# A change to a kernel

A Trainium2 kernel in raw Bass. Each change is traced through the code before it is run; then its result is given, and at the end why.

## The inputs

The reference program's inputs, by name, type and shape:

~~~text
x: float32 [625, 512]
src: int32 [20625]
dst: int32 [20625]
edge_type_4: int32 [20625]
edge_weight: float32 [20625]
L0_gnn_W_self: float32 [512, 512]
L0_gnn_b_self: float32 [512]
L0_gnn_W_rel: float32 [4, 512, 512]
L0_gnn_b_rel: float32 [4, 512]
L0_gnn_ln1_g: float32 [512]
L0_gnn_ln1_b: float32 [512]
L0_gnn_ln2_g: float32 [512]
L0_gnn_ln2_b: float32 [512]
L0_gnn_W_ffn1: float32 [512, 1024]
L0_gnn_b_ffn1: float32 [1024]
L0_gnn_W_ffn2: float32 [1024, 512]
L0_gnn_b_ffn2: float32 [512]
~~~

## The kernel

This version passes the check below. Parts that the changes do not touch are left out, as marked.

~~~python
from contextlib import ExitStack
import concourse.bass as bass
from concourse import mybir
F32 = mybir.dt.float32
F32R = mybir.dt.float32r
F16 = mybir.dt.float16
I32 = mybir.dt.int32
ALU = mybir.AluOpType
ACT = mybir.ActivationFunctionType
AX = mybir.AxisListType
P = 128
LO_SCALE = 4096.0
EPS = 1e-5
def gnn_layer(nc, x, src, dst, etype, ew, W_self, b_self, W_rel, b_rel, ln1_g, ln1_b, ln2_g, ln2_b,
              W1, b1, W2, b2, out):
    N, D = x.shape
    E = src.shape[0]
    R = W_rel.shape[0]
    F = W1.shape[1]
    KD = D // P
    KF = F // P
    NT = -(-N // P)
    NP = NT * P
    ROWS = [min(P, N - c * P) for c in range(NT)]
    EK = N // 5
    ET = E // EK
    EG = 3
    EP = ET // EG
    BW = 16
    BC = BW * R
    NB = NP // BW
    HB = 4
    HC = HB * BC
    HD = HB * BW
    NQ = NB // HB
    SL = 6
    RATE = round(EK * N / E)
    LAG, LEAD = 7, 6
    WINDOW = [(max(0, RATE * j - LAG), min(BW, RATE * j + LEAD)) for j in range(SL)]
    WD = max(hi - lo for lo, hi in WINDOW)
    W0 = [min(lo, BW - WD) for lo, _ in WINDOW]
    WK = WD * R
    RING = 2 * SL
    LATE = 2 * HB
    assert EK * ET == E and EG * EP == ET and R * EK <= 512
    UC = 1024
    EARLY = 3
    FG = [(0, 3 * P), (3 * P, NP - 3 * P)]
    base = nc.sbuf_base + (-nc.sbuf_base) % 64
    def sb(name, shape, dt, kb):
        return nc.alloc_sbuf_tensor_at(name, shape, dt, offset=base + int(kb * 1024))
# ... lines 52 to 55 left out
    x1T_hi = sb("x1T_hi", [P, KD, NP], F32R, 64)
    x1T_lo = sb("x1T_lo", [P, KD, NP], F32R, 74)
    onehot = sb("onehot", [P, RING, NP], F16, 84)
    wkey = sb("wkey", [P, RING, 2 * WK], F16, 99)
    gkey = sb("gkey", [P, 2 * HC], F16, 99)
    keq = sb("keq", [P, 2, SL, WK], F16, 202.25)
    iota_win = sb("iota_win", [P, SL, WK], F16, 203.5)
    AT_hi = sb("AT_hi", [P, 2, NT, HC], F32R, 102)
    AT_lo = sb("AT_lo", [P, 2, NT, HC], F32R, 112)
    A32 = sb("A32", [P, NT, HC], F32, 122)
    G_hi = sb("G_hi", [P, KD, R, P], F32R, 127)
    G_lo = sb("G_lo", [P, KD, R, P], F32R, 135)
    h32 = sb("h32", [P, NT, D], F32, 127)
    hT = [sb("hT0", [P, 2, KD, P], F32R, 56), sb("hT1", [P, 2, KD, P], F32R, 137)]
    h_hi = sb("h_hi", [P, NT, D], F32R, 143)
    h_lo = sb("h_lo", [P, NT, D], F32R, 153)
    x1 = sb("x1", [P, NT, D], F32, 163)
    bself_bc = sb("bself_bc", [P, D], F32, 173)
    g1_bc = sb("g1_bc", [P, D], F32, 175)
    b1_bc = sb("b1_bc", [P, D], F32, 177)
    stage = sb("stage", [P, 3, UC], F32, 179)
    onehot_3 = sb("onehot_3", [P, SL, NP], F16, 179)
    wkey_3 = sb("wkey_3", [P, SL, 2 * WK], F16, 186.5)
    fields = sb("fields", [P, 4, ET + SL], F32, 191)
    iota_src = sb("iota_src", [P, NP], F16, 193.75)
    zeros = sb("zeros", [P, 64], F16, 195.125)
    ident = sb("ident", [P, P], F32, 195.25)
    ones = sb("ones", [P, P], F32, 195.75)
    key_off = sb("key_off", [P, NB, 4], F32, 196.25)
    SB = 3
    slot = sb("slot", [P, SB, 4, SL], F32, 196.875)
    select = sb("select", [P, R, R], F32, 195)
    A_sum = sb("A_sum", [P, HC], F32, 197.25)
    brel_sb = sb("brel_sb", [R, D], F32, 198.25)
    tbuf = sb("tbuf", [P, D], F32, 200.25)
    D4 = sb("D4", [R, P], F32, 204.25)
    small = sb("small", [P, 160], F32, 204.75)
    away = sb("away", [P, NP], F16, 205.5)
    f_i32 = sb("f_i32", [P, NB + 8], I32, 206.75)
    raw = sb("raw", [EP, 4, EG * EK], I32, 102)
    TF = sb("TF", [EP, 4, EG * EK], F32, 108)
    w16 = sb("w16", [EP, EG * EK], F16, 114)
    iota_blk = sb("iota_blk", [P, NB], F32, 115)
    ind = sb("ind", [EP, EG, NB], F32, 115.25)
    ov = sb("ov", [EP, EG, NB], F32, 116)
    uu = sb("uu", [EP, EG, NB], F32, 116.5)
    from_min = sb("from_min", [EP, EG, NB], F32, 117)
    from_max = sb("from_max", [EP, EG, NB], F32, 117.5)
    miss = sb("miss", [EP, 3, EG, NB], F32, 118.25)
    fcol = sb("fcol", [P, NB], F32, 118)
    W1_hi = sb("W1_hi", [P, KD, F], F32R, 84)
    W1_lo = sb("W1_lo", [P, KD, F], F32R, 102)
    W2_hi = sb("W2_hi", [P, KF, D], F32R, 143)
    W2_lo = sb("W2_lo", [P, KF, D], F32R, 127)
    u_hi = sb("u_hi", [P, KF, NP], F32R, 0)
    u_lo = sb("u_lo", [P, KF, NP], F32R, 20)
    u32 = sb("u32", [P, 2, 3 * P], F32, 40)
    x_again = sb("x_again", [P, NT, D], F32, 44)
    g2_bc = sb("g2_bc", [P, D], F32, 54)
    b2_bc = sb("b2_bc", [P, D], F32, 56)
# ... lines 116 to 140 left out
    psA = nc.alloc_psum_tensor("psA", [P, NT, 512], F32)
    psG = nc.alloc_psum_tensor("psG", [P, 2, 512], F32)
    psX = nc.alloc_psum_tensor("psX", [P, 512], F32)
    ctx = ExitStack()
    with ctx:
        def sem(name):
            return ctx.enter_context(nc.semaphore(name))
# ... lines 148 to 173 left out
        h_his = sem("h_his")
        h_los = sem("h_los")
        h_bs = sem("h_bs")
        w_hi = sem("w_hi")
        w_lo = sem("w_lo")
        w_lo_dve = sem("w_lo_dve")
        hT_ps = sem("hT_ps")
        hT_a = sem("hT_a")
        hT_b = sem("hT_b")
        self_ps = sem("self_ps")
        turned = sem("turned")
        xpad = sem("xpad")
        self_ev = sem("self_ev")
        gath = sem("gath")
        oh_act = sem("oh_act")
        away_in = sem("away_in")
        keq_in = sem("keq_in")
        blk_in = sem("blk_in")
        blk_used = sem("blk_used")
        gen_in = sem("gen_in")
        gen_m = sem("gen_m")
        gen_used = sem("gen_used")
        A_ps = sem("A_ps")
        A_lo_ev = sem("A_lo_ev")
        A_ev = sem("A_ev")
        AT_a = sem("AT_a")
        AT_b = sem("AT_b")
        A_s = sem("A_s")
        G_ps = sem("G_ps")
        G_a = sem("G_a")
        G_b = sem("G_b")
        D_ps = sem("D_ps")
        D_ev = sem("D_ev")
        deg_ps = sem("deg_ps")
        deg_m = sem("deg_m")
        deg_ev = sem("deg_ev")
        W_ps = sem("W_ps")
        t_out = sem("t_out")
        ln1_s = sem("ln1_s")
        ln1_v = sem("ln1_v")
        ln1_r = sem("ln1_r")
        ln1_n = sem("ln1_n")
        xhat_in = sem("xhat_in")
        x1_in = sem("x1_in")
        xT_ps = sem("xT_ps")
        xT_a = sem("xT_a")
        xT_b = sem("xT_b")
        U_ps = sem("U_ps")
        U_g = sem("U_g")
        U_a = sem("U_a")
        U_b = sem("U_b")
        x1b = sem("x1b")
        Y_ps = sem("Y_ps")
        ln2_v = sem("ln2_v")
        ln2_r = sem("ln2_r")
# ... lines 229 to 239 left out
        U_SELF, U_REL = 2, 2 + 2 * R
        for k in range(KD):
            units.append((W1[k * P:(k + 1) * P, :], W1_hi[:, k, :], W1_lo[:, k, :]))
        U_W1 = U_REL + KD
        for k in range(0, KF, 2):
            units.append((W2.rearrange("(k p) n -> p k n", p=P)[:, k:k + 2, :],
                          W2_hi[:, k:k + 2, :], W2_lo[:, k:k + 2, :]))
        NU = len(units)
        def stage_view(u):
            v = stage[:, u % 3, :]
            return v if U_REL <= u < U_W1 else v.rearrange("p (k n) -> p k n", k=2)
        def ring(b):
            i = b % 2 if b < LATE else (b - LATE) % 3
            if i == 2:
                return onehot_3[:, :, :], wkey_3[:, :, :]
            return onehot[:, i * SL:(i + 1) * SL, :], wkey[:, i * SL:(i + 1) * SL, :]
        def ring_free(eng, b):
            if b >= LATE + 3:
                eng.wait_ge(blk_used, b - 2)
            elif b == LATE + 2:
                eng.wait_ge(*split(U_REL - 1))
                eng.wait_ge(*split(U_REL - 2))
                eng.wait_ge(*split(1))
            elif b >= 2:
                eng.wait_ge(blk_used, b - 1)
        LAST_3 = max(b for b in range(LATE, NB) if (b - LATE) % 3 == 2)
        DVE_UNITS = [1] + list(range(U_REL, U_W1))
        POOL_UNITS = [u for u in range(NU) if u not in DVE_UNITS]
        def split(u):
            if u in DVE_UNITS:
                return w_lo_dve, DVE_UNITS.index(u) + 1
            return w_lo, POOL_UNITS.index(u) + 1
        def f32(ap):
            return ap.bitcast(F32)
        def G_banks(q):
            return (psG if q < NQ - 1 else psA[:, 0:2, :])[:, :, :].rearrange("p b (k n) -> p (b k) n", k=2)
        def U_bank(i):
            return psA[:, (i + 2) % NT, :]
        def self_bank(c):
            return [psX[:, :], psG[:, 1, :]][c % 2]
        def ybank(c):
            return [psG[:, 0, :], psG[:, 1, :], psX[:, :]][c % 3]
        def low_part(eng, u):
            eng.wait_ge(w_hi, u + 1)
            done = split(u)[0]
            eng.tensor_tensor(units[u][2], stage_view(u), f32(units[u][1]), ALU.subtract).then_inc(done, 1)
        def ln1_pool(c):
            g, pool, m = nc.gpsimd, nc.gpsimd, ROWS[c]
            pool.wait_ge(ln1_v, c + 1)
            g.tensor_scalar(ve1[0:m], mv1[0:m, 1:2], EPS, None, ALU.add).then_inc(ln1_s, 1)
            pool.wait_ge(ln1_s, 2 * c + 1)
            g.tensor_tensor(rs1[0:m], ve1[0:m], mhalf[0:m, 0:1], ALU.pow).then_inc(ln1_r, 1)
            pool.wait_ge(xhat_in, c + 1)
            g.tensor_tensor(tbuf[0:m, :], tbuf[0:m, :], g1_bc[0:m, :], ALU.mult).then_inc(ln1_s, 1)
            pool.wait_ge(ln1_s, 2 * c + 2)
            g.tensor_tensor(x1[0:m, c, :], tbuf[0:m, :], b1_bc[0:m, :], ALU.add).then_inc(x1_in, 1)
        def ln1_act(c):
            a, m = nc.scalar, ROWS[c]
            a.wait_ge(ln1_n, c + 1)
            a.activation(tbuf[0:m, :], tbuf[0:m, :], ACT.Identity, scale=rs1[0:m], bias=nm1[0:m]).then_inc(xhat_in, 1)
        def turn_act(c):
            a, m = nc.scalar, ROWS[c]
            a.wait_ge(xT_ps, c + 1)
            a.copy(x1T_hi[:, :, c * P:c * P + m],
                   psX[:, :].rearrange("p (k m) -> p k m", k=KD)[:, :, 0:m]).then_inc(xT_a, 1)
        @block.sync
        def _(sp):
            sp.dma_start(raw[:, 1, :], dst.rearrange("(p e) -> p e", p=EP)).then_inc(dst_in, 16)
            sp.dma_start(raw[:, 2, :], etype.rearrange("(p e) -> p e", p=EP)).then_inc(edges_in, 16)
            for c in range(NT):
                sp.dma_start(h32[0:ROWS[c], c, :], x[c * P:c * P + ROWS[c], :]).then_inc(x_in[c], 16)
            for u in range(NU):
                if u == 3:
                    for buf, vec in ((bself_bc, b_self), (g1_bc, ln1_g), (b1_bc, ln1_b)):
                        row = vec.rearrange("(a d) -> a d", a=1)
                        sp.dma_start(buf[:, :], row.broadcast_to([P, D])).then_inc(consts_in, 16)
                    sp.dma_start(brel_sb[:, :], b_rel).then_inc(consts_in, 16)
                    with nc.allow_non_contiguous_dma("bias by partition"):
                        sp.dma_start(bf1, b1.rearrange("(f p) -> p f", p=P)).then_inc(consts_in, 16)
                if u >= 3:
                    sp.wait_ge(*split(u - 3))
                if u == U_REL:
                    sp.wait_ge(blk_used, LAST_3 + 1)
                sp.dma_start(stage_view(u), units[u][0]).then_inc(stage_in[u % 3], 16)
            sp.wait_ge(W_ps, NT)
            for c in range(NT):
                sp.dma_start(x_again[0:ROWS[c], c, :], x[c * P:c * P + ROWS[c], :]).then_inc(late_in, 16)
            for buf, v in ((g2_bc, ln2_g), (b2_bc, ln2_b), (bf2_bc, b2)):
                sp.dma_start(buf[:, :], v.rearrange("(a d) -> a d", a=1).broadcast_to([P, D])).then_inc(late_in, 16)
            for c in range(NT):
                sp.wait_ge(y_out, c + 1)
                sp.dma_start(out[c * P:c * P + ROWS[c], :], ybuf[0:ROWS[c], c % 2, :]).then_inc(out_done[c % 2], 16)
            for i in range(2):
                sp.wait_ge(out_done[i], 16 * len(range(i, NT, 2)))
        @block.gpsimd
        def _(pool):
            chain = [0]
            def link(ins):
                chain[0] += 1
                ins.then_inc(pchain, 1)
                pool.wait_ge(pchain, chain[0])
            g = nc.gpsimd
            g.iota(iota_blk[:, :], [[BW, NB]], base=0, channel_multiplier=0, allow_small_or_imprecise_dtypes=True)
            g.iota(negt, [[-1, EG]], base=0, channel_multiplier=-EG, allow_small_or_imprecise_dtypes=True)
            g.memset(mhalf, -0.5)
            g.memset(ones[:, :], 1.0).then_inc(blk_iotas, 1)
            g.iota(iota_src[:, :], [[1, NP]], base=0, channel_multiplier=0, allow_small_or_imprecise_dtypes=True)
            for j in range(SL):
                g.iota(iota_win[:, j, :], [[1, WK]], base=W0[j] * R, channel_multiplier=0,
                       allow_small_or_imprecise_dtypes=True)
            link(g.memset(key_off[:, :, :], 0.0))
            g.iota(key_off[:, :, 1], [[BC, NB]], base=0, channel_multiplier=0, allow_small_or_imprecise_dtypes=True)
            link(g.memset(ident[:, :], 0.0))
            g.affine_select(out=ident[:, :], in_=ident[:, :], compare_op=ALU.not_equal, fill=1.0, base=0,
                            pattern=[[-1, P]], channel_multiplier=1)
            link(g.memset(select[:, :, :], 0.0))
            for r in range(R):
                g.memset(select[:, r, r:r + 1], 1.0)
            g.memset(zeros[:, :], 0.0).then_inc(iotas, 1)
            pool.wait_ge(xstat, 1)
            link(g.tensor_scalar(var_e, mv[:, :, 1], EPS, None, ALU.add))
            g.tensor_tensor(rstd, var_e, mhalf, ALU.pow).then_inc(xrstd, 1)
            low_part(pool, 0)
            pool.wait_ge(consts_in, 16 * 5)
            for c in range(NT):
                m = ROWS[c]
                pool.wait_ge(h_act, c + 1)
                g.tensor_tensor(x1[0:m, c, :], h32[0:m, c, :], bself_bc[0:m, :], ALU.add).then_inc(h_bs, 1)
            for c in range(NT):
                m = ROWS[c]
                pool.wait_ge(h_his, c + 1)
                g.tensor_tensor(h_lo[0:m, c, :], h32[0:m, c, :], f32(h_hi[0:m, c, :]), ALU.subtract).then_inc(h_los, 1)
            def sum_A(q):
                pool.wait_ge(A_ev, q + 1)
                if q >= 1:
                    pool.wait_ge(D_ps, q)
                link(g.tensor_tensor(A_sum[:, :], A32[:, 0, :], A32[:, 1, :], ALU.add))
                for s in range(2, NT):
                    i = g.tensor_tensor(A_sum[:, :], A_sum[:, :], A32[:, s, :], ALU.add)
                    if s < NT - 1:
                        link(i)
                i.then_inc(A_s, 1)
            for u in range(U_SELF, U_REL):
                if u == U_REL - 3:
                    sum_A(0)
                if u == U_REL - 2:
                    pool.wait_ge(self_ps, NT)
                low_part(pool, u)
            for q in range(1, NQ):
                sum_A(q)
                if q % 2 == 0:
                    ln1_pool(q // 2 - 1)
            ln1_pool(NT - 1)
            pool.wait_ge(W_ps, NT)
            for u in range(U_W1, NU):
                low_part(pool, u)
            pool.wait_ge(late_in, 16 * (NT + 3))
            for c in range(NT):
                m = ROWS[c]
                pool.wait_ge(xT_ps, c + 1)
                g.tensor_tensor(x_again[0:m, c, :], x_again[0:m, c, :], b2_bc[0:m, :], ALU.add)
                g.tensor_tensor(x1[0:m, c, :], x1[0:m, c, :], bf2_bc[0:m, :], ALU.add).then_inc(x1b, 1)
            for c in range(NT):
                m, b = ROWS[c], c % 2
                pool.wait_ge(ln2_v, c + 1)
                link(g.tensor_scalar(ve2[0:m, b:b + 1], mv2[0:m, b, 1:2], EPS, None, ALU.add))
                g.tensor_tensor(rs2[0:m, b:b + 1], ve2[0:m, b:b + 1], mhalf[0:m, 0:1], ALU.pow).then_inc(ln2_r, 1)
        @block.scalar
        def _(act):
            a = nc.scalar
            act.dma_start(raw[:, 3, :], ew.bitcast(I32).rearrange("(p e) -> p e", p=EP)).then_inc(edges_in, 16)
            act.dma_start(raw[:, 0, :], src.rearrange("(p e) -> p e", p=EP)).then_inc(edges_in, 16)
            def high_part(u):
                act.wait_ge(stage_in[u % 3], 16 * (u // 3 + 1))
                if u == U_REL:
                    act.wait_ge(blk_used, NB)
                if u == U_W1:
                    act.wait_ge(G_ps, 2 * NQ)
                a.copy(units[u][1], stage_view(u)).then_inc(w_hi, 1)
            act.wait_ge(blk_iotas, 1)
            a.activation(nm1, ones[:, 0:1], ACT.Relu).then_inc(table_in, 1)
            act.wait_ge(edges_in, 16 * 3)
            a.copy(w16[:, :], raw[:, 3, :].bitcast(F32)).then_inc(w_high_in, 1)
            act.wait_ge(w_high_in, 1)
            a.copy(TF[:, 2, :], w16[:, :]).then_inc(w_high_in, 1)
            a.copy(TF[:, 0, :], raw[:, 0, :]).then_inc(srcs, 1)
            high_part(0)
            high_part(1)
            act.wait_ge(xnmr, 1)
            def h_of(c):
                m = ROWS[c]
                a.activation(h32[0:m, c, :], h32[0:m, c, :], ACT.Relu, scale=rstd[0:m, c:c + 1],
                             bias=nmr[0:m, c:c + 1]).then_inc(h_act, 1)
            def h_high(c):
                a.copy(h_hi[0:ROWS[c], c, :], h32[0:ROWS[c], c, :]).then_inc(h_his, 1)
            def hT_high(c):
                m = ROWS[c]
                act.wait_ge(hT_ps, c + 1)
                if c >= 2:
                    act.wait_ge(self_ps, c - 1)
                a.copy(hT[c % 2][:, 0, :, 0:m],
                       psG[:, 0, :].rearrange("p (k m) -> p k m", k=KD)[:, :, 0:m]).then_inc(hT_a, 1)
            def onehot_last(b):
                act.wait_ge(gath, b + 1)
                if b == 0:
                    act.wait_ge(iotas, 1)
                ring_free(act, b)
                if b >= 1:
                    act.wait_ge(oh_act, b)
                a.activation(away[0:EK, :], iota_src[0:EK, :], ACT.Abs, scale=-1.0,
                             bias=slot[0:EK, b % SB, 0, SL - 1:SL]).then_inc(away_in, 1)
                act.wait_ge(away_in, b + 1)
                a.activation(ring(b)[0][0:EK, SL - 1, :], away[0:EK, :], ACT.Relu, scale=-1.0,
                             bias=ones[0:EK, 0:1]).then_inc(oh_act, 1)
            h_of(0)
            h_of(1)
            hT_high(0)
            for c in range(2, NT):
                h_of(c)
            hT_high(1)
            onehot_last(0)
            onehot_last(1)
            high_part(U_SELF)
            act.wait_ge(h_act, NT)
            for c in range(NT):
                h_high(c)
            for c in range(2, NT):
                hT_high(c)
                onehot_last(c)
                if c < HB:
                    high_part(U_SELF + c - 1)
            def A_low_weights(q):
                act.wait_ge(A_ps, q + 1)
                if q >= 1:
                    act.wait_ge(A_s, q)
                    act.wait_ge(AT_b, q)
                a.mul(A32[:, :, :], psA[:, :, HC:2 * HC], 1.0 / LO_SCALE).then_inc(A_lo_ev, 1)
            def A_high(q):
                act.wait_ge(A_ev, q + 1)
                if q >= 2:
                    act.wait_ge(G_ps, 2 * (q - 1))
                a.copy(AT_hi[:, q % 2, :, :], A32[:, :, :]).then_inc(AT_a, 1)
            def G_high(q, banks):
                act.wait_ge(G_ps, 2 * q + banks[-1] + 1)
                if q == 0:
                    act.wait_ge(h_bs, NT)
                    act.wait_ge(h_los, NT)
                    act.wait_ge(self_ps, NT)
                if q % 2 == 0 and q >= 2:
                    act.wait_ge(W_ps, q // 2)
                h, k0, k1 = q % 2, 2 * banks[0], 2 * banks[-1] + 2
                a.copy(G_hi[:, k0:k1, :, h * HD:(h + 1) * HD],
                       G_banks(q)[:, k0:k1, :].rearrange("p k (d r) -> p k r d", r=R)).then_inc(G_a, len(banks))
            A_low_weights(0)
            onehot_last(HB + 1)
            A_high(0)
            high_part(U_SELF + NT - 2)
            for u in range(U_SELF + NT - 1, U_REL):
                high_part(u)
                if u < U_SELF + NT + 1:
                    onehot_last(u - (U_SELF + NT - 1) + HB + 2)
            for q in range(NQ):
                b, after, more = HB * (q + 2), q + 1 < NQ, q + 2 < NQ
                if q % 2 == 0:
                    if more:
# ... lines 505 to 514 left out
                    else:
                        for u in range(U_REL, U_REL + KD - 1):
                            high_part(u)
                else:
# ... lines 519 to 529 left out
                if q % 2 == 1 and after:
                    ln1_act(q // 2)
            for u in range(U_REL + KD - 1, NU - 1):
                high_part(u)
            ln1_act(NT - 1)
            i = 0
            for g0, n in FG:
                for f in range(KF):
                    if i == NT:
                        turn_act(NT - 1)
                    act.wait_ge(U_ps, i + 1)
                    if i >= 2:
                        act.wait_ge(U_b, i - 1)
                    a.activation(u32[:, i % 2, 0:n], U_bank(i)[:, 0:n], ACT.Gelu,
                                 bias=bf1[:, f:f + 1]).then_inc(U_g, 1)
# ... lines 545 to 548 left out
        def _(dve):
            v = nc.vector
            chain = [0]
            def link(ins):
                chain[0] += 1
                ins.then_inc(dchain, 1)
                dve.wait_ge(dchain, chain[0])
            def firsts(q):
                return [dve.value_load(f_i32[0:1, HB * q + i:HB * q + i + 1], min_val=0, max_val=ET)
                        for i in range(HB)]
# ... lines 559 to 566 left out
            dve.wait_ge(fcnt, 1)
            v.tensor_copy(f_i32[:, 0:NB], psX[:, 0:NB]).then_inc(first_in, 1)
            v.tensor_copy(fcol[:, :], psX[:, 0:NB]).then_inc(first_in, 1)
            v.memset(fields[:, :, ET:ET + SL], -1.0)
            def row_stats(c):
                dve.wait_ge(x_in[c], 16)
                return v.bn_stats(stats[0:ROWS[c], c, :], h32[0:ROWS[c], c, :])
            dve.wait_ge(edges_in, 16 * 3)
            v.scalar_tensor_tensor(out=TF[:, 1, :], in0=raw[:, 1, :], scalar=float(R), in1=raw[:, 2, :],
                                   op0=ALU.mult, op1=ALU.add)
            row_stats(0)
            dve.wait_ge(w_high_in, 2)
            link(v.tensor_tensor(TF[:, 3, :], raw[:, 3, :].bitcast(F32), TF[:, 2, :], ALU.subtract))
            v.tensor_scalar(TF[:, 3, :], TF[:, 3, :], LO_SCALE, None, ALU.mult).then_inc(efields, 1)
            for c in range(1, NT):
                i = row_stats(c)
            dve.wait_ge(first_in, 1)
            r = firsts(0)
            link(i)
            for c in range(NT):
                i = v.bn_aggr(mv[0:ROWS[c], c, :], stats[0:ROWS[c], c, :])
            i.then_inc(xstat, 1)
            link(v.tensor_reduce(dmin, dst_t, AX.X, ALU.min))
            v.tensor_tensor(from_max[:, :, :], blk3, dmax3, ALU.subtract)
            link(v.tensor_tensor(from_min[:, :, :], blk3, dmin.unsqueeze(2).broadcast_to([EP, EG, NB]), ALU.subtract))
            link(v.scalar_tensor_tensor(out=ov[:, :, :], in0=from_min[:, :, :], scalar=float(-BW), in1=ind[:, :, :],
                                        op0=ALU.is_gt, op1=ALU.is_gt))
            v.tensor_scalar(from_max[:, :, :], from_max[:, :, :], float(1 - BW), None, ALU.max)
            v.tensor_scalar(from_min[:, :, :], from_min[:, :, :], 0.0, None, ALU.min)
            dve.wait_ge(xrstd, 1)
            v.scalar_tensor_tensor(out=nmr, in0=mv[:, :, 0], scalar=-1.0, in1=rstd, op0=ALU.mult,
                                   op1=ALU.mult).then_inc(xnmr, 1)
            def pick(b, first):
                if b >= SB:
                    dve.wait_ge(oh_act, b - SB + 1)
                off = key_off[0:EK, b, :].unsqueeze(2).broadcast_to([EK, 4, SL])
                v.tensor_tensor(slot[0:EK, b % SB, :, :], fields[0:EK, :, bass.ds(first, SL)], off,
                                ALU.subtract).then_inc(gath, 1)
            def build(b):
                dve.wait_ge(gath, b + 1)
                f = slot[0:EK, b % SB, :, :]
                v.tensor_tensor(keq[0:EK, b % 2, :, :], iota_win[0:EK, :, :],
                                f[:, 1, :].unsqueeze(2).broadcast_to([EK, SL, WK]), ALU.is_equal).then_inc(keq_in, 1)
                ring_free(dve, b)
                if (b + 1) % HB:
                    pick(b + 1, r[(b + 1) % HB])
                oh, wk = ring(b)
                for j in range(SL - 1):
                    v.tensor_scalar(oh[0:EK, j, :], iota_src[0:EK, :], f[:, 0, j:j + 1], None, ALU.is_equal)
                dve.wait_ge(keq_in, b + 1)
                v.tensor_tensor(wk[0:EK, :, :].rearrange("e s (h n) -> e s h n", h=2),
                                keq[0:EK, b % 2, :, :].unsqueeze(2).broadcast_to([EK, SL, 2, WK]),
                                f[:, 2:4, :].rearrange("e h s -> e s h").unsqueeze(3).broadcast_to([EK, SL, 2, WK]),
                                ALU.mult).then_inc(blk_in, 1)
            def low_A(q):
                dve.wait_ge(AT_a, q + 1)
                if q >= 2:
                    dve.wait_ge(G_ps, 2 * (q - 1))
                v.tensor_tensor(AT_lo[:, q % 2, :, :], A32[:, :, :], f32(AT_hi[:, q % 2, :, :]),
                                ALU.subtract).then_inc(AT_b, 1)
            def evac_A(q):
                dve.wait_ge(A_lo_ev, q + 1)
                v.tensor_tensor(A32[:, :, :], psA[:, :, 0:HC], A32[:, :, :], ALU.add).then_inc(A_ev, 1)
            def evac_G(q, banks):
                h, k0, k1 = q % 2, 2 * banks[0], 2 * banks[-1] + 2
                dve.wait_ge(G_a, 2 * q + banks[-1] + 1)
                v.tensor_tensor(G_lo[:, k0:k1, :, h * HD:(h + 1) * HD],
                                G_banks(q)[:, k0:k1, :].rearrange("p k (d r) -> p k r d", r=R),
                                f32(G_hi[:, k0:k1, :, h * HD:(h + 1) * HD]), ALU.subtract).then_inc(G_b, len(banks))
            def evac_D(q):
                h = q % 2
                dve.wait_ge(D_ps, q + 1)
                if q % 2 == 0 and q >= 2:
                    dve.wait_ge(W_ps, q // 2)
                v.tensor_copy(D4[:, h * HD:(h + 1) * HD], psX[0:R, 0:HD]).then_inc(D_ev, 1)
            def inv_deg(c):
                m = ROWS[c]
                dve.wait_ge(deg_ps, c + 1)
                v.tensor_scalar(rdeg[0:m, c:c + 1], psG[0:m, 0, 0:1], 1.0, None, ALU.max).then_inc(deg_m, 1)
                dve.wait_ge(deg_m, c + 1)
                v.reciprocal(rdeg[0:m, c:c + 1], rdeg[0:m, c:c + 1]).then_inc(deg_ev, 1)
            def ln1_a(c):
                m = ROWS[c]
                dve.wait_ge(W_ps, c + 1)
                dve.wait_ge(deg_ev, c + 1)
                if c >= 1:
                    dve.wait_ge(x1_in, c)
                v.scalar_tensor_tensor(out=tbuf[0:m, :], in0=psX[0:m, :], scalar=rdeg[0:m, c:c + 1],
                                       in1=x1[0:m, c, :], op0=ALU.mult, op1=ALU.add).then_inc(t_out, 1)
                dve.wait_ge(t_out, 2 * c + 1)
                v.bn_stats(st1[0:m], tbuf[0:m, :]).then_inc(t_out, 1)
                dve.wait_ge(t_out, 2 * c + 2)
                v.bn_aggr(mv1[0:m], st1[0:m]).then_inc(ln1_v, 1)
            def ln1_b(c):
                m = ROWS[c]
                dve.wait_ge(ln1_r, c + 1)
                v.scalar_tensor_tensor(out=nm1[0:m], in0=mv1[0:m, 0:1], scalar=-1.0, in1=rs1[0:m],
                                       op0=ALU.mult, op1=ALU.mult).then_inc(ln1_n, 1)
            def turn_low(c):
                m = ROWS[c]
                dve.wait_ge(xT_a, c + 1)
                v.tensor_tensor(x1T_lo[:, :, c * P:c * P + m],
                                psX[:, :].rearrange("p (k m) -> p k m", k=KD)[:, :, 0:m],
                                f32(x1T_hi[:, :, c * P:c * P + m]), ALU.subtract).then_inc(xT_b, 1)
            def general(q):
                with dve.If(flag > 0):
                    dve.wait_ge(blk_used, HB * (q + 1))
                    with dve.Fori(0, ET) as t:
                        v.tensor_copy(gslot[0:EK, :], fields[0:EK, :, bass.ds(t, 1)].squeeze(2)).then_inc(gen_m, 1)
                        dve.wait_ge(gen_m, t * 2 + (q * ET * 2 + 1))
                        v.tensor_scalar(gslot[0:EK, 1:2], gslot[0:EK, 1:2], float(q * HC), None,
                                        ALU.subtract).then_inc(gen_m, 1)
                        dve.wait_ge(gen_m, t * 2 + (q * ET * 2 + 2))
                        v.tensor_scalar(onehot[0:EK, 0, :], iota_src[0:EK, :], gslot[0:EK, 0:1], None, ALU.is_equal)
                        for part in range(2):
                            i = v.tensor_scalar(gkey[0:EK, part * HC:(part + 1) * HC], iota_src[0:EK, 0:HC],
                                                gslot[0:EK, 1:2], gslot[0:EK, 2 + part:3 + part],
                                                ALU.is_equal, ALU.mult)
                        i.then_inc(gen_in, 1)
                        dve.wait_ge(gen_used, t + (q * ET + 1))
            def self_low(c):
                m = ROWS[c]
                dve.wait_ge(hT_a, c + 1)
                v.tensor_tensor(hT[c % 2][:, 1, :, 0:m], psG[:, 0, :].rearrange("p (k m) -> p k m", k=KD)[:, :, 0:m],
                                f32(hT[c % 2][:, 0, :, 0:m]), ALU.subtract).then_inc(hT_b, 1)
            def self_add(c):
                m = ROWS[c]
                dve.wait_ge(self_ps, c + 1)
                dve.wait_ge(h_bs, c + 1)
                v.tensor_tensor(x1[0:m, c, :], self_bank(c)[0:m], x1[0:m, c, :], ALU.add).then_inc(self_ev, 1)
            dve.wait_ge(eT, 1)
            for b in range(2):
# ... lines 699 to 702 left out
            dve.wait_ge(first_in, 2)
            link(v.tensor_tensor(uu[:, :, :], fcol[0:EP, :].unsqueeze(1).broadcast_to([EP, EG, NB]),
                                 negt.unsqueeze(2).broadcast_to([EP, EG, NB]), ALU.add))
            v.scalar_tensor_tensor(out=miss[:, 0, :, :], in0=uu[:, :, :], scalar=0.5, in1=ov[:, :, :],
                                   op0=ALU.is_gt, op1=ALU.mult)
            v.scalar_tensor_tensor(out=from_max[:, :, :], in0=uu[:, :, :], scalar=float(RATE), in1=from_max[:, :, :],
                                   op0=ALU.mult, op1=ALU.subtract)
            link(v.scalar_tensor_tensor(out=from_min[:, :, :], in0=uu[:, :, :], scalar=float(-RATE),
                                        in1=from_min[:, :, :], op0=ALU.mult, op1=ALU.add))
            v.scalar_tensor_tensor(out=miss[:, 1, :, :], in0=from_max[:, :, :], scalar=LEAD - 0.5, in1=ov[:, :, :],
                                   op0=ALU.is_gt, op1=ALU.mult)
            link(v.scalar_tensor_tensor(out=miss[:, 2, :, :], in0=from_min[:, :, :], scalar=LAG + 0.5, in1=ov[:, :, :],
                                        op0=ALU.is_gt, op1=ALU.mult))
            v.tensor_reduce(vsum, miss[:, :, :, :].rearrange("p a g b -> p (a g b)"), AX.X, ALU.add).then_inc(viol, 1)
            self_low(0)
            low_part(dve, 1)
# ... lines 719 to 817 left out
            for c in range(NT):
# ... lines 819 to 825 left out
                v.scalar_tensor_tensor(out=t2buf[0:m, b, :], in0=t2buf[0:m, b, :], scalar=mv2[0:m, b, 0:1],
                                       in1=g2_bc[0:m, :], op0=ALU.subtract, op1=ALU.mult).then_inc(y_g, 1)
                dve.wait_ge(y_g, c + 1)
                dve.wait_ge(ln2_r, c + 1)
                if c >= 2:
                    dve.wait_ge(out_done[b], 16 * (c // 2))
                v.scalar_tensor_tensor(out=ybuf[0:m, b, :], in0=t2buf[0:m, b, :], scalar=rs2[0:m, b:b + 1],
                                       in1=x_again[0:m, c, :], op0=ALU.mult, op1=ALU.add).then_inc(y_out, 1)
        @block.tensor
        def _(pe):
            def mm(o, l, r, start, stop=False):
                return nc.tensor.matmul(o, l, r, start=start, stop=stop, skip_group_check=True)
            pe.wait_ge(blk_iotas, 1)
# ... lines 839 to 845 left out
            for f in range(4):
                for g in range(EG):
                    c0 = (f % 2) * ET + g * EP
                    i = nc.tensor.transpose(psA[0:EK, f // 2, c0:c0 + EP], TF[:, f, g * EK:(g + 1) * EK],
                                            ident[0:EP, 0:EP])
            i.then_inc(eT, 1)
            def turn_h(c):
                m = ROWS[c]
                pe.wait_ge(h_act, c + 1)
                if c >= 1:
                    pe.wait_ge(hT_b, c)
                for k in range(KD):
                    i = nc.tensor.transpose(psG[:, 0, k * P:k * P + m], h32[0:m, c, k * P:(k + 1) * P],
                                            ident[0:m, 0:m])
                i.then_inc(hT_ps, 1)
            def self_product(c):
                m = ROWS[c]
                pe.wait_ge(hT_b, c + 1)
                pe.wait_ge(*split(0))
# ... lines 865 to 868 left out
                for k in range(KD):
                    mm(o, t[:, 0, k, 0:m], wself_hi[:, k, :], k == 0)
                    mm(o, t[:, 1, k, 0:m], wself_hi[:, k, :], False)
                    i = mm(o, t[:, 0, k, 0:m], wself_lo[:, k, :], False, k == KD - 1)
                i.then_inc(self_ps, 1)
            def build(q, blocks):
                for i in blocks:
# ... lines 876 to 878 left out
                    for j in range(SL):
# ... lines 880 to 884 left out
                        for t in range(NT):
                            o = psA[:, t, :].rearrange("p (h n) -> p h n", h=2)[:, :, c0:c1]
                            last = mm(o, oh[0:EK, j, t * P:(t + 1) * P], keys,
                                      i == 0 and j == 0, i == HB - 1 and j == SL - 1)
                    last.then_inc(blk_used, 1)
            def finish_A(q):
                with pe.If(flag > 0):
                    pe.wait_ge(gen_in, q * ET + 1)
                    general_tile(True).then_inc(gen_used, 1)
                    with pe.Fori(1, ET) as t:
                        pe.wait_ge(gen_in, t + (q * ET + 1))
                        general_tile(False).then_inc(gen_used, 1)
                mm(psA[0:64, NT - 1, 0:2], zeros[:, :], zeros[:, 0:2], False, True).then_inc(A_ps, 1)
            def general_tile(start):
                for t in range(NT):
                    i = mm(psA[:, t, :], onehot[0:EK, 0, t * P:(t + 1) * P], gkey[0:EK], start)
                return i
            def G_hi_A(q, k):
                if 1 <= q < NQ - 1:
                    pe.wait_ge(G_b, 2 * (q - 1) + k // 2 + 1)
                pe.wait_ge(AT_a, q + 1)
                o = G_banks(q)[:, k, :]
                for s in range(NT):
                    m = ROWS[s]
                    mm(o, h_hi[0:m, s, k * P:(k + 1) * P], AT_hi[0:m, q % 2, s, :], k % 2 == 0 and s == 0)
                    mm(o, h_lo[0:m, s, k * P:(k + 1) * P], AT_hi[0:m, q % 2, s, :], False)
            def G_lo_A(q, k):
                pe.wait_ge(AT_b, q + 1)
                o = G_banks(q)[:, k, :]
                for s in range(NT):
                    m = ROWS[s]
                    last = mm(o, h_hi[0:m, s, k * P:(k + 1) * P], AT_lo[0:m, q % 2, s, :], False, s == NT - 1)
                if k % 2 == 1:
                    last.then_inc(G_ps, 1)
            def degrees(q):
                pe.wait_ge(A_s, q + 1)
                if q >= 1:
                    pe.wait_ge(D_ev, q)
                for r in range(R):
                    i = mm(psX[0:R, 0:HD], select[:, r, :], A_sum[:, :].rearrange("p (d r) -> p r d", r=R)[:, r, :],
                           r == 0, r == R - 1)
                i.then_inc(D_ps, 1)
            def turn_x1(c):
                m = ROWS[c]
                pe.wait_ge(x1_in, c + 1)
                for k in range(KD):
                    i = nc.tensor.transpose(psX[:, k * P:k * P + m], x1[0:m, c, k * P:(k + 1) * P], ident[0:m, 0:m])
                i.then_inc(xT_ps, 1)
            def ffn1_hi(i, group, tiles, start):
                g0, n = group
                f, o = i % KF, U_bank(i)[:, 0:n]
                for k in tiles:
                    w = W1_hi[:, k, f * P:(f + 1) * P]
                    mm(o, w, x1T_hi[:, k, g0:g0 + n], start and k == 0)
                    mm(o, w, x1T_lo[:, k, g0:g0 + n], False)
            def rel_product(c):
                m = ROWS[c]
                pe.wait_ge(D_ev, 2 * c + 2)
                mm(psX[0:m, :], D4[:, 0:m], brel_sb[:, :], True)
                pe.wait_ge(G_a, 4 * c + 4)
                for r in range(R):
                    if c == 0:
                        pe.wait_ge(*split(U_SELF + 2 * r + 1))
                    for k in range(KD):
                        mm(psX[0:m, :], G_hi[:, k, r, 0:m], wrel_hi[:, r, k, :], False)
                        mm(psX[0:m, :], G_hi[:, k, r, 0:m], wrel_lo[:, r, k, :], False)
                pe.wait_ge(G_b, 4 * c + 4)
                mm(psG[0:m, 0, 0:1], D4[:, 0:m], ones[0:R, 0:1], True, True).then_inc(deg_ps, 1)
                for r in range(R):
                    for k in range(KD):
                        i = mm(psX[0:m, :], G_lo[:, k, r, 0:m], wrel_hi[:, r, k, :], False,
                               r == R - 1 and k == KD - 1)
                i.then_inc(W_ps, 1)
# ... lines 958 to 960 left out
            pe.wait_ge(turned, 2)
            mm(psA[:, NT - 1, 0:1], ones[0:EP, :], vsum, True, True).then_inc(vcnt, 1)
            self_product(0)
            pe.wait_ge(regs_in, 1)
# ... lines 965 to 972 left out
            self_product(NT - 1)
            for q in range(NQ):
                c, after = q // 2, q + 1 < NQ
                pe.wait_ge(A_ev, q + 1)
                if q % 2 == 0:
                    build(q + 1, range(0, 2))
# ... lines 979 to 994 left out
                else:
# ... lines 996 to 1012 left out
                    else:
                        pe.wait_ge(w_hi, U_REL + KD - 1)
                        for f in range(EARLY):
                            ffn1_hi(f, FG[0], range(0, KD - 1), True)
# ... lines 1017 to 1052 left out
_INS = ["x", "src", "dst", "edge_type_4", "edge_weight", "L0_gnn_W_self", "L0_gnn_b_self", "L0_gnn_W_rel",
        "L0_gnn_b_rel", "L0_gnn_ln1_g", "L0_gnn_ln1_b", "L0_gnn_ln2_g", "L0_gnn_ln2_b", "L0_gnn_W_ffn1",
        "L0_gnn_b_ffn1", "L0_gnn_W_ffn2", "L0_gnn_b_ffn2"]
def kernel(**inputs):
# ... lines 1057 to 1061 left out
    for name in _INS:
        a = np.ascontiguousarray(inputs[name])
        arrays[f"in_{name}"] = a
        args.append(nc.dram_tensor(f"in_{name}", a.shape, mybir.dt.from_np(a.dtype), kind="ExternalInput").ap())
    shape = inputs["x"].shape
    args.append(nc.dram_tensor("out_0", shape, F32, kind="ExternalOutput").ap())
# ... lines 1068 to 1071 left out
~~~

## The check

Each version is built for the chip and then run in the instruction-level simulator with its race detector on. The run must end, and the outputs must be finite and agree with the reference within bounds. A version can fail by a data race, a semaphore race, a deadlock, NaN or inf, wrong values, a read of memory that it has not written, or a refusal by the build. The simulator fills memory that was never written with NaN and refuses most reads of bytes that still belong to an earlier tile.

## Change 1, to the kernel above

~~~diff
--- before.py
+++ after.py
@@ -81,11 +81,11 @@
     zeros = sb("zeros", [P, 64], F16, 195.125)
     ident = sb("ident", [P, P], F32, 195.25)
     ones = sb("ones", [P, P], F32, 195.75)
+    ones_r = sb("ones_r", [P, P], F32R, 195.75)
     key_off = sb("key_off", [P, NB, 4], F32, 196.25)
     SB = 3
     slot = sb("slot", [P, SB, 4, SL], F32, 196.875)
-    select = sb("select", [P, R, R], F32, 195)
-    A_sum = sb("A_sum", [P, HC], F32, 197.25)
+    A_diag = sb("A_diag", [P, HD, R], F32, 197.25)
     brel_sb = sb("brel_sb", [R, D], F32, 198.25)
     tbuf = sb("tbuf", [P, D], F32, 200.25)
     D4 = sb("D4", [R, P], F32, 204.25)
@@ -198,7 +198,7 @@
         A_ev = sem("A_ev")
         AT_a = sem("AT_a")
         AT_b = sem("AT_b")
-        A_s = sem("A_s")
+        D_m = sem("D_m")
         G_ps = sem("G_ps")
         G_a = sem("G_a")
         G_b = sem("G_b")
@@ -352,9 +352,6 @@
             link(g.memset(ident[:, :], 0.0))
             g.affine_select(out=ident[:, :], in_=ident[:, :], compare_op=ALU.not_equal, fill=1.0, base=0,
                             pattern=[[-1, P]], channel_multiplier=1)
-            link(g.memset(select[:, :, :], 0.0))
-            for r in range(R):
-                g.memset(select[:, r, r:r + 1], 1.0)
             g.memset(zeros[:, :], 0.0).then_inc(iotas, 1)
             pool.wait_ge(xstat, 1)
             link(g.tensor_scalar(var_e, mv[:, :, 1], EPS, None, ALU.add))
@@ -369,27 +366,12 @@
                 m = ROWS[c]
                 pool.wait_ge(h_his, c + 1)
                 g.tensor_tensor(h_lo[0:m, c, :], h32[0:m, c, :], f32(h_hi[0:m, c, :]), ALU.subtract).then_inc(h_los, 1)
-            def sum_A(q):
-                pool.wait_ge(A_ev, q + 1)
-                if q >= 1:
-                    pool.wait_ge(D_ps, q)
-                link(g.tensor_tensor(A_sum[:, :], A32[:, 0, :], A32[:, 1, :], ALU.add))
-                for s in range(2, NT):
-                    i = g.tensor_tensor(A_sum[:, :], A_sum[:, :], A32[:, s, :], ALU.add)
-                    if s < NT - 1:
-                        link(i)
-                i.then_inc(A_s, 1)
             for u in range(U_SELF, U_REL):
-                if u == U_REL - 3:
-                    sum_A(0)
                 if u == U_REL - 2:
                     pool.wait_ge(self_ps, NT)
                 low_part(pool, u)
-            for q in range(1, NQ):
-                sum_A(q)
-                if q % 2 == 0:
-                    ln1_pool(q // 2 - 1)
-            ln1_pool(NT - 1)
+            for c in range(NT):
+                ln1_pool(c)
             pool.wait_ge(W_ps, NT)
             for u in range(U_W1, NU):
                 low_part(pool, u)
@@ -471,7 +453,6 @@
             def A_low_weights(q):
                 act.wait_ge(A_ps, q + 1)
                 if q >= 1:
-                    act.wait_ge(A_s, q)
                     act.wait_ge(AT_b, q)
                 a.mul(A32[:, :, :], psA[:, :, HC:2 * HC], 1.0 / LO_SCALE).then_inc(A_lo_ev, 1)
             def A_high(q):
@@ -636,9 +617,12 @@
             def evac_D(q):
                 h = q % 2
                 dve.wait_ge(D_ps, q + 1)
+                v.tensor_tensor(A_diag[0:R, :, :], psX[0:R, 0:HC].rearrange("p (d r) -> p d r", r=R),
+                                ident[0:R, 0:R].unsqueeze(1).broadcast_to([R, HD, R]), ALU.mult).then_inc(D_m, 1)
                 if q % 2 == 0 and q >= 2:
                     dve.wait_ge(W_ps, q // 2)
-                v.tensor_copy(D4[:, h * HD:(h + 1) * HD], psX[0:R, 0:HD]).then_inc(D_ev, 1)
+                dve.wait_ge(D_m, q + 1)
+                v.tensor_reduce(D4[:, h * HD:(h + 1) * HD], A_diag[0:R, :, :], AX.X, ALU.add).then_inc(D_ev, 1)
             def inv_deg(c):
                 m = ROWS[c]
                 dve.wait_ge(deg_ps, c + 1)
@@ -917,12 +901,13 @@
                 if k % 2 == 1:
                     last.then_inc(G_ps, 1)
             def degrees(q):
-                pe.wait_ge(A_s, q + 1)
+                pe.wait_ge(AT_b, q + 1)
                 if q >= 1:
                     pe.wait_ge(D_ev, q)
-                for r in range(R):
-                    i = mm(psX[0:R, 0:HD], select[:, r, :], A_sum[:, :].rearrange("p (d r) -> p r d", r=R)[:, r, :],
-                           r == 0, r == R - 1)
+                for s in range(NT):
+                    m = ROWS[s]
+                    mm(psX[:, 0:HC], ones_r[0:m, :], AT_hi[0:m, q % 2, s, :], s == 0)
+                    i = mm(psX[:, 0:HC], ones_r[0:m, :], AT_lo[0:m, q % 2, s, :], False, s == NT - 1)
                 i.then_inc(D_ps, 1)
             def turn_x1(c):
                 m = ROWS[c]
~~~

### Trace

1. Hunks in order.
 - Buffers: `ones_r` (F32R, 195.75) is a second name on the bytes of `ones`. `select` and `A_sum` go, and `A_diag` [P, HD, R] takes 197.25.
 - Semaphores: `A_s` goes and `D_m` arrives.
 - Pool setup: the `select` memsets and one `link` go.
 - Pool main: `sum_A` and its waits on `A_ev` and `D_ps` go. `ln1_pool(c)` runs in a plain loop.
 - `A_low_weights`: the wait on `A_s` goes.
 - `evac_D`: a multiply by `ident` into `A_diag`, a wait on `D_m`, then a reduce into `D4`.
 - `degrees`: waits `AT_b`, and multiplies `ones_r` by `AT_hi` and `AT_lo` into `psX[:, 0:HC]`.

2. Shapes. The layout fits NT = 5, NP = 640, R = 4, D = 512, KD = 4. Then BC = 64, HC = 256, HD = 64, NB = 40, NQ = 10. `A_diag` is 64*4*4 = 1024 bytes, 197.25 to 198.25, where `brel_sb` begins. `slot` takes 3*4*6*4 = 288 bytes from 196.875 and ends near 197.16. `ones_r` is 512 bytes, exactly the bytes of `ones`, ending at `key_off`. No overlap is new other than the intended one.

3. Does the arithmetic give the old degrees? With stationary [m, 128] of ones, each of 128 output rows holds the sum over m of A[s, d*R+r]. `s == 0` starts, the other nine matmuls accumulate, and the last one stops. Since hi + lo reproduces A32, the column sum is the old one. Rows of the last tile beyond m are dropped: they stand for source nodes past N, which no edge names, so they hold zeros. `evac_D` takes row p of 0..3, multiplies column (d, r) by ident[p, r], and sums over r. That leaves D4[p, d] = degree of d under relation p, the shape [4, 64] as before. Values agree.

4. Operand rules. The matmul has F32R on both sides, 256 columns, 1 KiB of the 2 KiB bank. The multiply has one PSUM input and one SBUF input; the Trainium skill's PSUM page allows a VectorE instruction one PSUM tensor input. The reduce is SBUF to SBUF in F32 along the free axis. All start at partition 0.

5. Who writes `ones_r`? Only `g.memset(ones[:, :], 1.0).then_inc(blk_iotas, 1)`, under the name `ones`; PE does `pe.wait_ge(blk_iotas, 1)` at its start. The bytes are therefore written and ordered, and 1.0 needs no rounding. No printed instruction writes under the name `ones_r`, nor produces it as F32R, unlike `h_hi` or `AT_hi`. Might the build require an F32R operand to be produced as F32R? The Trainium skill does not say. This remains a risk, not a finding.

6. Is `ident` ready for DVE in `evac_D(0)`? `affine_select` writes it on Pool, followed now directly by `g.memset(zeros[:, :], 0.0).then_inc(iotas, 1)`. The removed `link` used to make Pool wait in between. By the GPSIMD page each core takes its own 16 partitions in turn and an instruction completes when all eight cores are done, so the zeros memset completing means every core has finished its share of `affine_select`. `onehot_last(0)` waits `iotas` on ACT. Its `oh_act` presumably feeds PE's build, whose waits are partly left out; `D_ps` comes after that work. The chain reaches DVE well before the first `evac_D`. The ident memset itself keeps its `link`.

7. `A_low_weights(q)` overwrites A32. Old readers: `sum_A` (gone), `evac_A(q-1)`, `A_high(q-1)` and `low_A(q-1)`. `act.wait_ge(AT_b, q)` covers `low_A(q-1)`, which itself waited `AT_a`, the completion of `A_high(q-1)`, which had waited `A_ev` from `evac_A(q-1)`. For q = 1, AT_b >= 1; for q = 9, AT_b >= 9. No reader remains uncovered.

8. `AT_hi[q%2]` and `AT_lo[q%2]` gain a later reader, `degrees(q)`. `A_high(q+2)` and `low_A(q+2)` wait G_ps 2*(q+1), which covers the G products of q, and degrees if PE issues it earlier. If degrees comes after them, a second chain holds: `A_high(q+2)` waits A_ev q+3, hence A_lo_ev, hence A_ps q+3 from `finish_A(q+2)`. The PE loop runs `build(q + 1, ...)` in iteration q, so tile q+2 is finished in iteration q+1, after degrees(q) in its natural place. Matmuls complete in program order by the TensorE page, so the reads are over. `low_A` follows `AT_a` and inherits this.

9. The last reuse: `W1_lo` at 102 covers 16 KiB for F = 1024, 102 to 118, over `AT_hi` (102 to 112) and part of `AT_lo`. `degrees(9)` reads slot 1, 107 to 112 and 117 to 122. DVE writes `W1_lo` by `low_part`. If those calls follow `evac_D(9)` on DVE, its `D_ps` wait covers them; if PE issues degrees(9) ahead of the last G product, a `G_ps` wait would. The calls lie in the lines left out, so no fault can be asserted.

10. Can the new wait close a cycle? `degrees(q)` waits AT_b q+1, from `low_A(q)`. `evac_D(q)` waits D_ps q+1. A cycle needs `evac_D(q)` ahead of `low_A(q)` on DVE, or PE work that `low_A(q)` needs after degrees(q). `low_A(q)` needs A_ev, AT_a and G_ps 2*(q-1), the products of q-2, from an earlier iteration. `G_lo_A(q)` already waits the same AT_b. DVE's call order is left out; `low_A` early is what feeds the G products.

11. psX sharing. degrees now writes all 128 partitions rather than R of them. Earlier users, such as self product 4 and the relation product, overlapped quadrant 0, so they already needed ordering. For self product 4, `A_ev` is waited on PE at the loop head. For degrees(2) after the relation product 0, the old A_s 3 preceded `ln1_pool(0)`, so it did not itself cover `ln1_a(0)`; whatever orders these is in the lines left out. Degrees(q+1) waits D_ev q+1, after both instructions of `evac_D(q)`.

12. `A_diag`: the reduce waits D_m q+1 (1, 5, 10 for q = 0, 4, 9), with one increment per call. The next multiply follows D_ps q+2, which follows D_ev q+1, so the read is over. `D4` keeps its W_ps wait before the write.

13. Pool's `ln1_pool` loop keeps its order c = 0..4 and waits only ln1 semaphores. Nothing waits on `A_s` in the printed lines.

14. Weighing. No printed line gives a certain fault. The riskiest new access is degrees reading `AT_hi`/`AT_lo`: steady-state reuse is closed by `act.wait_ge(A_ev, q + 1)` through `A_ps`. Three doubts remain: the F32R alias at the build, the placement of the `W1_lo` writes, and DVE's order of `low_A` and `evac_D`. The forecast is a pass, with moderate confidence.

Verdict before the run: it passes the check (chance of passing: 56 in 100).

### Result

The version read memory that it had not written, or went out of bounds.

~~~text
RuntimeError: Attempt to read data for sbuf tensor ones_r_82 (id: 39) accessed memory that's potentially conflicting with
  - ones_81 (line 51, 
~~~

## Trying a fix

The message refuses a read through `ones_r_82` (id 39), because the bytes may belong to `ones_81`. The number 51 goes with `ones_81` and is the `return` inside `sb`; the rest is cut. The change places `ones_r` at 195.75, on the 512 bytes of `ones`, and `degrees` reads it as stationary operand. The only printed writer of those bytes is `g.memset(ones[:, :], 1.0)`, so waits order the value but do not make it data of `ones_r`. A repair can supply bytes written through `ones_r`, while `ones` stays readable for `onehot_last` and `rel_product`. Writing at 195.75 would take them from `ones`. `wkey` ends by 101.4375, since `WD` is at most 13, and `AT_hi` starts at 102: 512 bytes fit from 101.5. An ACT copy also produces F32R like `h_hi`.

~~~diff
--- before.py
+++ after.py
@@ -82,5 +82,5 @@
     ident = sb("ident", [P, P], F32, 195.25)
     ones = sb("ones", [P, P], F32, 195.75)
-    ones_r = sb("ones_r", [P, P], F32R, 195.75)
+    ones_r = sb("ones_r", [P, P], F32R, 101.5)
     key_off = sb("key_off", [P, NB, 4], F32, 196.25)
     SB = 3
@@ -401,4 +401,5 @@
             act.wait_ge(blk_iotas, 1)
             a.activation(nm1, ones[:, 0:1], ACT.Relu).then_inc(table_in, 1)
+            a.copy(ones_r[:, :], ones[:, :])
             act.wait_ge(edges_in, 16 * 3)
             a.copy(w16[:, :], raw[:, 3, :].bitcast(F32)).then_inc(w_high_in, 1)
~~~

`ones_r` now has its own bytes and writer. ACT copies after `blk_iotas`; the later `A_high` on ACT raises `AT_a`, `low_A` passes that on as `AT_b`, and `degrees` waits there, so no new semaphore is needed. The printed buffers leave 101.5 to 102 free throughout. Risks are a left-out buffer in that gap, and the first run of `degrees`, which may expose a hidden race on `psX` or on the slots that `W1_lo` reuses. A pass is likelier than not. Chance of passing: 72 in 100.

The patched version passed the check.

The run confirms that `ones_r`, written by its own ACT copy at 101.5, is accepted, and that no race on `psX` or the `W1_lo` slots was reported; the patched version was not run on a chip. The patch lifts the refusal and adds no wait. It gives up the shared address: 512 more bytes per partition and one more copy. That no left-out buffer holds live data at 101.5 to 102 rested on unprinted lines.

## Why change 1 failed

The deciding rule comes from the stated check: most reads through one tensor are refused when the bytes still belong to another that wrote them. Semaphore order does not enter into it. In the printed lines before the change, `ones` was written and read under its own name alone, which kept them clear of the rule.

A chip would not be harmed by the shared bytes, by the code: both names cover the same 512 bytes per partition, the memset carries the increment of `blk_iotas`, and PE has `pe.wait_ge(blk_iotas, 1)` first. The patch leaves the same values for `degrees` to read, so what it mends is the ownership that the check enforces, not a fault that a chip would meet.

The trace in hindsight. Step 5 went wrong. It found that the only write is made as `ones`, concluded "The bytes are therefore written and ordered", and only then noted that no printed instruction writes under the name `ones_r`. It assumed that sharing an address makes a write count for both tensors, and sent the doubt to the build's F32R rules instead of the stated refusal of bytes owned by an earlier tile.

Step 2 had already let the pair through as "the intended one". The two `sb` lines at 195.75, one memset and no write to `ones_r` were enough to show it, so step 14's "No printed line gives a certain fault" was false as well.

Rechecked sizes hold: `A_diag` 1024 bytes, `slot` 288, and `AT_hi` slot 1 at 107 to 112 KiB. Step 9's F = 1024 follows from `UC = 1024` and the unsplit `stage_view` for W1. Of the three doubts in step 14, only the alias touched the fault; the order of the `W1_lo` writes and of `low_A` and `evac_D` did not stop the patched version.

To carry over. When a change adds a second fixed-address tensor over live bytes to get another dtype, check that the same tensor is both written and read: under this checker a second allocation needs, for most reads, its own write, and so its own bytes while the first is still in use.
